# Per-group table stores, a group-pipelined batch-norm tail with the mean folded into the affine step, and a fused compare-and-count in the prologue search

A Trainium2 kernel in raw Bass, reviewed for correctness before it was run.

## The reference

~~~python
import numpy as np
import jax
import jax.numpy as jnp
def _softmax(x, axis=-1):
    return jax.nn.softmax(x, axis=axis)
def _gelu(x):
    return jax.nn.gelu(x, approximate=True)
def _silu(x):
    return jax.nn.silu(x)
def _sigmoid(x):
    return jax.nn.sigmoid(x)
def _layernorm(x, axis=-1, eps=1e-05):
    m = jnp.mean(x, axis=axis, keepdims=True)
    v = jnp.var(x, axis=axis, keepdims=True)
    return (x - m) / jnp.sqrt(v + eps)
def _scatter_add(tgt, idx, src, axis=0):
    return tgt.at[idx].add(src)
def _segment_sum(src, seg, n):
    return jax.ops.segment_sum(src, seg, n)
kernel_name = 'mk_gnn_preln_d2_gnn_r16_6fbc54'
def setup_inputs(seed: int=0):
    np.random.seed(seed)
    _w = jnp.asarray
    def _rec_inputs():
        import jax
        import jax.numpy as jnp
        _gk = jax.random.key(seed)
        x = -0.000202 + 1 * jax.random.normal(jax.random.fold_in(_gk, 1), (6250, 64), jnp.float32)
        src = jax.random.randint(jax.random.fold_in(_gk, 2), (200000,), 0, 6250, jnp.int32)
        dst = jax.random.randint(jax.random.fold_in(_gk, 3), (200000,), 0, 6250, jnp.int32)
        _o = jnp.argsort(dst, stable=True)
        src = src[_o]
        dst = dst[_o]
        edge_attr_16 = 0.000312547 + 1.00004 * jax.random.normal(jax.random.fold_in(_gk, 11), (200000, 16), jnp.float32)
        return (x, src, dst, edge_attr_16)
    x, src, dst, edge_attr_16 = _rec_inputs()
    def _L0_gnn_setup():
        import jax, jax.numpy as jnp
        import numpy as np
        N = 6250
        E = 62500
        C = 64
        H = 4
        O = C // H
        NEG_SLOPE = 0.2
        def _gatv2_layer(x, src, dst, Wl, Wr, a, b):
            xl = (x @ Wl).reshape(N, H, O)
            xr = (x @ Wr).reshape(N, H, O)
            s = jax.nn.leaky_relu(xl[src] + xr[dst], NEG_SLOPE)
            e = jnp.einsum('eho,ho->eh', s, a)
            m = jax.ops.segment_max(e, dst, num_segments=N)
            ex = jnp.exp(e - m[dst])
            denom = jax.ops.segment_sum(ex, dst, num_segments=N)
            alpha = ex / (denom[dst] + 1e-16)
            out = jax.ops.segment_sum(xl[src] * alpha[:, :, None], dst, num_segments=N)
            return out.reshape(N, H * O) + b
        key = jax.random.key(seed)
        ks = jax.random.split(key, 14)
        x = jax.random.normal(ks[0], (N, C), dtype=jnp.float32)
        edge_index = jax.random.randint(ks[1], (2, E), 0, N, dtype=jnp.int64)
        s = 1.0 / np.sqrt(C)
        params = {}
        for l in range(3):
            params[f'Wl{l + 1}'] = jax.random.normal(ks[2 + 4 * l], (C, H * O), dtype=jnp.float32) * s
            params[f'Wr{l + 1}'] = jax.random.normal(ks[3 + 4 * l], (C, H * O), dtype=jnp.float32) * s
            params[f'a{l + 1}'] = jax.random.normal(ks[4 + 4 * l], (H, O), dtype=jnp.float32) * s
            params[f'b{l + 1}'] = jnp.zeros((H * O,), dtype=jnp.float32)
        return {'x': x, 'edge_index': edge_index, **params}
    _L0_gnn_all = _L0_gnn_setup()
    _L0_gnn_in = {k: v for k, v in _L0_gnn_all.items() if k in ('Wl1', 'Wr1', 'a1', 'b1', 'Wl2', 'Wr2', 'a2', 'b2', 'Wl3', 'Wr3', 'a3', 'b3')}
    del _L0_gnn_all
    def _L1_gnn_setup():
        import jax, jax.numpy as jnp
        import numpy as np
        N_NODES = 3125
        N_EDGES = 62500
        IN_SIZE = 64
        OUT_SIZE = 64
        EDGE_DIM = 16
        BN_EPS = 1e-05
        GIN_EPS = 0.0
        key = jax.random.key(seed)
        ks = jax.random.split(key, 10)
        s = 1.0 / np.sqrt(IN_SIZE)
        return {'x': jax.random.normal(ks[0], (N_NODES, IN_SIZE), dtype=jnp.float32), 'edge_index': jax.random.randint(ks[1], (2, N_EDGES), 0, N_NODES, dtype=jnp.int64), 'edge_attr': jax.random.normal(ks[2], (N_EDGES, EDGE_DIM), dtype=jnp.float32), 'W_edge': jax.random.uniform(ks[3], (IN_SIZE, EDGE_DIM), jnp.float32, -s, s), 'b_edge': jnp.zeros((IN_SIZE,), jnp.float32), 'W1': jax.random.uniform(ks[4], (OUT_SIZE, IN_SIZE), jnp.float32, -s, s), 'b1': jnp.zeros((OUT_SIZE,), jnp.float32), 'gamma': jnp.ones((OUT_SIZE,), jnp.float32), 'beta': jnp.zeros((OUT_SIZE,), jnp.float32), 'W2': jax.random.uniform(ks[5], (OUT_SIZE, OUT_SIZE), jnp.float32, -1.0 / np.sqrt(OUT_SIZE), 1.0 / np.sqrt(OUT_SIZE)), 'b2': jnp.zeros((OUT_SIZE,), jnp.float32)}
    _L1_gnn_all = _L1_gnn_setup()
    _L1_gnn_in = {k: v for k, v in _L1_gnn_all.items() if k in ('W_edge', 'b_edge', 'W1', 'b1', 'gamma', 'beta', 'W2', 'b2')}
    del _L1_gnn_all
    return {'x': x, 'src': src, 'dst': dst, 'edge_attr_16': edge_attr_16, 'L0_gnn_Wl1': _L0_gnn_in['Wl1'], 'L0_gnn_Wr1': _L0_gnn_in['Wr1'], 'L0_gnn_a1': _L0_gnn_in['a1'], 'L0_gnn_b1': _L0_gnn_in['b1'], 'L0_gnn_Wl2': _L0_gnn_in['Wl2'], 'L0_gnn_Wr2': _L0_gnn_in['Wr2'], 'L0_gnn_a2': _L0_gnn_in['a2'], 'L0_gnn_b2': _L0_gnn_in['b2'], 'L0_gnn_Wl3': _L0_gnn_in['Wl3'], 'L0_gnn_Wr3': _L0_gnn_in['Wr3'], 'L0_gnn_a3': _L0_gnn_in['a3'], 'L0_gnn_b3': _L0_gnn_in['b3'], 'L1_gnn_W_edge': _L1_gnn_in['W_edge'], 'L1_gnn_b_edge': _L1_gnn_in['b_edge'], 'L1_gnn_W1': _L1_gnn_in['W1'], 'L1_gnn_b1': _L1_gnn_in['b1'], 'L1_gnn_gamma': _L1_gnn_in['gamma'], 'L1_gnn_beta': _L1_gnn_in['beta'], 'L1_gnn_W2': _L1_gnn_in['W2'], 'L1_gnn_b2': _L1_gnn_in['b2']}
def reference(x, src, dst, edge_attr_16, L0_gnn_Wl1, L0_gnn_Wr1, L0_gnn_a1, L0_gnn_b1, L0_gnn_Wl2, L0_gnn_Wr2, L0_gnn_a2, L0_gnn_b2, L0_gnn_Wl3, L0_gnn_Wr3, L0_gnn_a3, L0_gnn_b3, L1_gnn_W_edge, L1_gnn_b_edge, L1_gnn_W1, L1_gnn_b1, L1_gnn_gamma, L1_gnn_beta, L1_gnn_W2, L1_gnn_b2):
    import jax
    import jax.numpy as jnp
    def _L0_gnn_ref(x, edge_index, Wl1, Wr1, a1, b1, Wl2, Wr2, a2, b2, Wl3, Wr3, a3, b3):
        import jax, jax.numpy as jnp
        import numpy as np
        N = 6250
        E = 62500
        C = 64
        H = 4
        O = C // H
        NEG_SLOPE = 0.2
        def _gatv2_layer(x, src, dst, Wl, Wr, a, b):
            xl = (x @ Wl).reshape(N, H, O)
            xr = (x @ Wr).reshape(N, H, O)
            s = jax.nn.leaky_relu(xl[src] + xr[dst], NEG_SLOPE)
            e = jnp.einsum('eho,ho->eh', s, a)
            m = jax.ops.segment_max(e, dst, num_segments=N)
            ex = jnp.exp(e - m[dst])
            denom = jax.ops.segment_sum(ex, dst, num_segments=N)
            alpha = ex / (denom[dst] + 1e-16)
            out = jax.ops.segment_sum(xl[src] * alpha[:, :, None], dst, num_segments=N)
            return out.reshape(N, H * O) + b
        src, dst = (edge_index[0], edge_index[1])
        h = jax.nn.relu(_gatv2_layer(x, src, dst, Wl1, Wr1, a1, b1))
        h = jax.nn.relu(_gatv2_layer(h, src, dst, Wl2, Wr2, a2, b2))
        h = _gatv2_layer(h, src, dst, Wl3, Wr3, a3, b3)
        return h
    def _L1_gnn_ref(x, edge_index, edge_attr, W_edge, b_edge, W1, b1, gamma, beta, W2, b2):
        import jax, jax.numpy as jnp
        import numpy as np
        N_NODES = 3125
        N_EDGES = 62500
        IN_SIZE = 64
        OUT_SIZE = 64
        EDGE_DIM = 16
        BN_EPS = 1e-05
        GIN_EPS = 0.0
        src = edge_index[0]
        dst = edge_index[1]
        ea = edge_attr @ W_edge.T + b_edge
        msg = jax.nn.relu(x[src] + ea)
        agg = jax.ops.segment_sum(msg, dst, num_segments=x.shape[0])
        h = (1.0 + GIN_EPS) * x + agg
        h = h @ W1.T + b1
        mean = jnp.mean(h, axis=0)
        var = jnp.var(h, axis=0)
        h = gamma * (h - mean) * jax.lax.rsqrt(var + BN_EPS) + beta
        h = jax.nn.relu(h)
        return h @ W2.T + b2
    edge_index = jnp.stack([src, dst])
    h = jnp.maximum(_layernorm(x, axis=-1), 0.0)
    x = x + _L0_gnn_ref(h, edge_index, L0_gnn_Wl1, L0_gnn_Wr1, L0_gnn_a1, L0_gnn_b1, L0_gnn_Wl2, L0_gnn_Wr2, L0_gnn_a2, L0_gnn_b2, L0_gnn_Wl3, L0_gnn_Wr3, L0_gnn_a3, L0_gnn_b3)
    h = jnp.maximum(_layernorm(x, axis=-1), 0.0)
    x = x + _L1_gnn_ref(h, edge_index, edge_attr_16, L1_gnn_W_edge, L1_gnn_b_edge, L1_gnn_W1, L1_gnn_b1, L1_gnn_gamma, L1_gnn_beta, L1_gnn_W2, L1_gnn_b2)
    return x
_drawn_inputs = setup_inputs
def setup_inputs(seed=0):
    import zlib
    import numpy as np
    out = dict(_drawn_inputs(seed))
    spreads = {'L0_gnn_b1': (0.0, 0.1),
     'L0_gnn_b2': (0.0, 0.1),
     'L0_gnn_b3': (0.0, 0.1),
     'L1_gnn_b_edge': (0.0, 0.1),
     'L1_gnn_b1': (0.0, 2.0),
     'L1_gnn_gamma': (1.0, 0.2),
     'L1_gnn_beta': (0.0, 0.1),
     'L1_gnn_b2': (0.0, 0.1)}
    factors = {'L0_gnn_Wr1': 200.0,
     'L0_gnn_a1': 2.777,
     'L0_gnn_Wr2': 200.0,
     'L0_gnn_a2': 64.0,
     'L0_gnn_Wr3': 200.0,
     'L0_gnn_a3': 200.0}
    for name, (base, spread) in spreads.items():
        noise = np.random.default_rng([zlib.crc32(name.encode()), seed]).standard_normal(out[name].shape)
        drawn = base * np.exp(spread * noise) if base else spread * noise
        out[name] = jnp.asarray(drawn.astype(out[name].dtype))
    for name, factor in factors.items():
        out[name] = (out[name] * factor).astype(out[name].dtype)
    return out
~~~

## The kernel before

This version passed the check below.

Parts that the change does not touch are left out, as marked.

~~~python
from contextlib import ExitStack
import numpy as np
import concourse.bass as bass
from concourse import mybir
ALU = mybir.AluOpType
ACT = mybir.ActivationFunctionType
AX = mybir.AxisListType
F32 = mybir.dt.float32
BF16 = mybir.dt.bfloat16
I16 = mybir.dt.int16
I32 = mybir.dt.int32
P = 128
N, C, H, O = 6250, 64, 4, 16
E, KE = 200000, 16
LAYERS = 3
G = 16
J = 1568
TURNS = J // G
PAIRS = TURNS // 2
GE = 3
GD = G - GE
EP = P * J
B = 49
NB = P * B
GB = 7
GROUPS = B // GB
EC = GE * P
ROUND = 1.5 * 2.0 ** 23
G1 = G + 1
HO = O + 1
V = H * HO
ROW = V + H
SR = 196
SROWS = EP // SR
ZERO_ROW = EP
NEG = -1.0e38
EPS = 1e-5
SLOPE = 0.2
LAST_PAD = N - (P - 1) * B
def build(nc, t):
    with ExitStack() as ctx:
        def sb(name, shape, dt=F32):
            return ctx.enter_context(nc.sbuf_tensor("sb_" + name, shape, dt))
        def sem(name):
            return ctx.enter_context(nc.semaphore(name))
        def two(name):
            return [sem(f"{name}{k}") for k in range(2)]
        xl_table = nc.dram_tensor("xl_table", (NB, C), F32, kind="Internal").ap()
        xr_table = nc.dram_tensor("xr_table", (NB, C), F32, kind="Internal").ap()
        marks = nc.dram_tensor("marks", (EP + NB, C), F32, kind="Internal").ap()
        state_rows = nc.dram_tensor("state_rows", (EP + 1 + P, ROW), F32, kind="Internal").ap()
        agg_rows = nc.dram_tensor("agg_rows", (EP + 1 + P, C), F32, kind="Internal").ap()
        splitters = nc.dram_tensor("splitters", (SROWS,), I32, kind="Internal").ap()
        ranks = nc.dram_tensor("ranks", (1 + NB,), I32, kind="Internal").ap()
        codes = nc.dram_tensor("codes", (TURNS + 2, EC), I16, kind="Internal").ap()
# ... lines 56 to 60 left out
        XL = sb("XL", [P, B, C])
        XR = sb("XR", [P, B, C])
# ... lines 63 to 148 left out
        pe_code = lr[0:TURNS].rearrange("p g c -> p (g c)")[:, 0:EC // 2].bitcast(I16)
        pe_src_r = lr[:].rearrange("p g c -> p (g c)")[:, EC:EC + TURNS * GE].bitcast(I32)
        src_r_flat = src_r[:].rearrange("p n a -> p (n a)")
        v_heads = v_in[:].rearrange("p (h o) g -> p h o g", h=H)
        v_lin = v_in[:, 0:C, :]
        lin_run = s_run[:, 0:C, :]
        zT = wide[0:C, 0:NB]
        uT = wide[0:C, NB:2 * NB]
        pG = ctx.enter_context(nc.psum_tensor("pG", [P, 2 * GE, 512], F32))
        pT, pP = pG[:, 0:2, :], pG[:, 2:4, :]
        pE = ctx.enter_context(nc.psum_tensor("pE", [P, 1024], F32))
        hT = xl[0:C, 0].rearrange("p g c -> p (g c)")[:, 0:GB * P].rearrange("p (i q) -> p i q", i=GB)
        bn = sb("bn", [C, 8])
        s_x, s_const, s_dst, s_weights = sem("x_in"), sem("constants_in"), sem("dst_in"), sem("weights_in")
        s_zero, s_filled, s_wblk0 = sem("zeros_ready"), sem("tables_zeroed"), sem("w_blk_zeroed")
        s_wblk = sem("w_blk_in")
        s_pro = sem("dve_prologue_steps")
        s_std = sem("std_ready")
        s_split, s_split_out, s_split_in = sem("splitters_cut"), sem("splitters_out"), sem("splitters_in")
        s_srow = sem("search_rows_found")
        s_searched = [sem(f"searched{g}") for g in range(GROUPS)]
        s_rank, s_rank_out, s_rank_in = sem("ranks_ready"), sem("ranks_out"), sem("ranks_in")
        s_index, s_masks = sem("node_edges_known"), sem("masks_ready")
        s_contT = sem("cont_turned")
        s_h = sem("h_ready")
        s_hT, s_hTc, s_pp, s_xlxr = sem("h_turned"), sem("hT_copied"), sem("xlxr_product"), sem("xlxr_copied")
        s_tab_l, s_tab_r = sem("xl_table_out"), sem("xr_table_out")
        s_marked, s_xr_first = sem("marks_scattered"), sem("xr_first_in")
        s_start = sem("runs_started")
# ... lines 178 to 191 left out
        s_rarg, s_rexp, s_rsc, s_rback = sem("run_args"), sem("run_exps"), sem("run_scans"), sem("run_carries_back")
        s_local, s_marg, s_mexp = sem("local_in"), sem("mend_args"), sem("mend_exps")
        s_mend, s_mended = sem("mend_ready"), sem("rows_mended")
        s_ends = sem("dve_run_end_steps")
        s_nrow = [sem(f"node_rows_in{g}") for g in range(GROUPS)]
        s_node = sem("dve_node_steps")
        s_attr, s_ea, s_ea_used = two("attr_in"), two("ea_ready"), sem("ea_used")
        s_lin, s_lin_relu = sem("lin_sum_ready"), sem("lin_relu_ready")
        s_gin = sem("dve_gin_steps")
        s_z, s_zT, s_zTc = sem("z_ready"), sem("z_turned"), sem("zT_copied")
        s_u, s_uc, s_sq, s_bnstd, s_bnp, s_y = (sem(n) for n in (
            "u_product", "u_copied", "u_squared", "bn_std_ready", "bn_params", "y_ready"))
        s_o, s_final, s_result = sem("o_product"), sem("final_ready"), sem("result_out")
        def chain(eng, signal, base=0):
            count = [0]
            def done(ins):
                count[0] += 1
                ins.then_inc(signal, 1)
            def last():
                eng.wait_ge(signal, base + count[0])
            return done, last, count
        K_TURN, K_ENDS, K_NODE, K_LIN = 6, 11, 4 * GROUPS, 3
        block = ctx.enter_context(nc.Block())
        @block.sync
        def _(sp):
# ... lines 217 to 220 left out
            sp.dma_start(ident[:, :], t["identity"]).then_inc(s_const, 16)
            sp.dma_start(node_no[:, :], t["node_no"]).then_inc(s_const, 16)
            sp.dma_start(run_no[:, :], t["run_no"]).then_inc(s_const, 16)
            sp.dma_start(code_no[:, :], t["code_no"]).then_inc(s_const, 16)
# ... lines 225 to 229 left out
            sp.wait_ge(s_split_out, 16)
            sp.dma_start(split_all, splitters.partition_broadcast(P)).then_inc(s_split_in, 16)
            sp.dma_start(w_gat[:, :], t["w_gat"]).then_inc(s_weights, 16)
            sp.dma_start(a_all[:, :], t["a_rows"].partition_broadcast(P)).then_inc(s_weights, 16)
            sp.dma_start(b_all[:, :], t["b_rows"].partition_broadcast(P)).then_inc(s_weights, 16)
            sp.dma_start(w1t[:, :], t["w1_t"]).then_inc(s_weights, 16)
            sp.dma_start(w2t[:, :], t["w2_t"]).then_inc(s_weights, 16)
            sp.dma_start(cols[:, 0:3], t["channel_cols"]).then_inc(s_weights, 16)
            sp.dma_start(be_all[:, :], t["b_edge"].partition_broadcast(P)).then_inc(s_weights, 16)
            sp.dma_start(b2_all[:, :], t["b2"].partition_broadcast(P)).then_inc(s_weights, 16)
# ... lines 240 to 264 left out
                sp.dma_start(code[k], codes[bass.ds(turn + 2, 1), :].rearrange("a e -> (a e)").partition_broadcast(P)
                             ).then_inc(s_code[k], 16)
                sp.wait_ge(s_xl[k], use * (16 * GD))
                sp.dma_start(idx[:, k, :], t["src_edges"][:, bass.ds(turn * G, G)]).then_inc(s_idx[k], 16)
                if marked:
                    sp.wait_ge(s_turned[k], use)
                    sp.dma_start(mark[:, k].rearrange("p g c -> p (g c)"),
                                 marks_runs[:, bass.ds(turn * (G * C), G * C)]).then_inc(s_mark[k], 16)
                else:
                    sp.wait_ge(s_ea[k], use - LAYERS * PAIRS)
                    sp.dma_start(attr[:, k, :], t["attr_t"][bass.ds(turn, 1)].rearrange("a p q -> (a p) q")).then_inc(s_attr[k], 16)
            with sp.Fori(0, LAYERS) as l:
                sp.wait_ge(s_xlxr, (l + 1) * GROUPS)
                sp.dma_start(xl_table.rearrange("(p b) c -> p (b c)", p=P), XL[:].rearrange("p b c -> p (b c)")).then_inc(s_tab_l, 16)
                sp.dma_start(xr_table.rearrange("(p b) c -> p (b c)", p=P), XR[:].rearrange("p b c -> p (b c)")).then_inc(s_tab_r, 16)
                sp.wait_ge(s_marked, (l + 1) * (16 * B))
                sp.sem_inc(s_passed, 1)
                with sp.Fori(0, PAIRS) as i:
                    for k in range(2):
                        turn_loads(l * PAIRS + i, 2 * i + k, k, True)
            sp.wait_ge(s_gin, K_LIN)
            sp.dma_start(xl_table.rearrange("(p b) c -> p (b c)", p=P), XL[:].rearrange("p b c -> p (b c)")).then_inc(s_tab_l, 16)
            with sp.Fori(0, PAIRS) as i:
                for k in range(2):
                    turn_loads(i + LAYERS * PAIRS, 2 * i + k, k, False)
            result = t["out"].rearrange("(p b) c -> p b c", p=P)
            for g in range(GROUPS):
                sl = slice(g * GB, (g + 1) * GB)
                sp.wait_ge(s_final, g + 1)
                sp.dma_start(result[:, sl, :], XR[:, sl, :]).then_inc(s_result, 16)
            sp.wait_ge(s_result, 16 * GROUPS)
        @block.gpsimd
        def _(pool):
            def gather(dst, table, index):
                return pool.indirect_dma_start(out=dst, out_offset=None, in_=table,
                                               in_offset=bass.IndirectOffsetOnAxis(ap=index, axis=0))
            def scatter(table, index, src):
                return pool.indirect_dma_start(out=table, out_offset=bass.IndirectOffsetOnAxis(ap=index, axis=0),
                                               in_=src, in_offset=None)
            for g in range(GROUPS):
                pool.wait_ge(s_srow, g + 1)
                for b in range(g * GB, (g + 1) * GB):
                    gather(searched_i[:, b, :], t["dst_rows"], search_row[:, b:b + 1]).then_inc(s_searched[g], 16)
            pool.wait_ge(s_filled, 16 * (4 + J // B))
            pool.wait_ge(s_index, 1)
            def turn_gathers(use, k):
                pool.wait_ge(s_used[k], use)
                pool.wait_ge(s_idx[k], (use + 1) * 16)
                pool.sem_inc(s_passed, 1)
                for j in range(GD):
                    gather(xl[:, k, j, :], xl_table, idx[:, k, j:j + 1]).then_inc(s_xl[k], 16)
            with pool.Fori(0, LAYERS) as l:
                for g in range(GROUPS):
                    pool.wait_ge(s_xlxr, l * GROUPS + (g + 1))
                    pool.sem_inc(s_passed, 1)
                    for b in range(g * GB, (g + 1) * GB):
                        scatter(marks, first_edge[:, b:b + 1], XR[:, b, :]).then_inc(s_marked, 16)
                pool.wait_ge(s_tab_r, (l + 1) * 16)
                pool.wait_ge(s_tab_l, (l + 1) * 16)
                pool.sem_inc(s_passed, 1)
                gather(xr_first[:, :], xr_table, run_first[:, 0:1]).then_inc(s_xr_first, 16)
                with pool.Fori(0, PAIRS) as i:
                    for k in range(2):
                        turn_gathers(l * PAIRS + i, k)
                pool.wait_ge(s_stored[0], (l + 1) * (16 * PAIRS))
                pool.wait_ge(s_stored[1], (l + 1) * (16 * PAIRS))
                pool.sem_inc(s_passed, 1)
                gather(local[:, :], state_rows, run_row[:, 0:1]).then_inc(s_local, 16)
                pool.wait_ge(s_mend, l + 1)
                pool.sem_inc(s_passed, 1)
                scatter(state_rows, mend_row[:, 0:1], mend[:, :]).then_inc(s_mended, 16)
                pool.wait_ge(s_mended, (l + 1) * 16)
                pool.sem_inc(s_passed, 1)
                for g in range(GROUPS):
                    for b in range(g * GB, (g + 1) * GB):
                        gather(node_rows[:, b, :], state_rows, last_edge[:, b:b + 1]).then_inc(s_nrow[g], 16)
            pool.wait_ge(s_tab_l, (LAYERS + 1) * 16)
            with pool.Fori(0, PAIRS) as i:
                for k in range(2):
                    turn_gathers(i + LAYERS * PAIRS, k)
            pool.wait_ge(s_stored[0], (LAYERS + 1) * (16 * PAIRS))
            pool.wait_ge(s_stored[1], (LAYERS + 1) * (16 * PAIRS))
            gather(local[:, 0:C], agg_rows, run_row[:, 0:1]).then_inc(s_local, 16)
            pool.wait_ge(s_mend, LAYERS + 1)
            scatter(agg_rows, mend_row[:, 0:1], mend[:, 0:C]).then_inc(s_mended, 16)
            pool.wait_ge(s_mended, (LAYERS + 1) * 16)
            for g in range(GROUPS):
                for b in range(g * GB, (g + 1) * GB):
                    gather(node_rows[:, b, 0:C], agg_rows, last_edge[:, b:b + 1]).then_inc(s_nrow[g], 16)
# ... lines 354 to 356 left out
        def _(pe):
# ... lines 358 to 363 left out
            def pe_gather(use, k):
# ... lines 365 to 367 left out
                for a in range(GE):
                    for m in range(GB):
                        for part in range(3):
                            product = pe.matmul(pG[:, k * GE + a, 0:GB * C], one_hot[k][:, m, a * P:(a + 1) * P],
                                                xl_part[part][:, m * GB * C:(m + 1) * GB * C],
                                                start=(m == 0 and part == 0), stop=(m == GB - 1 and part == 2))
                product.then_inc(s_pg[k], 1)
            with pe.Fori(0, LAYERS) as l:
                for g in range(GROUPS):
# ... lines 377 to 379 left out
                    for i in range(GB):
                        product = pe.transpose(place(pT, i)[0:C, :], h[:, g * GB + i, :], ident[:, :])
                    product.then_inc(s_hT, 1)
                    pe.wait_ge(s_hTc, l * GROUPS + (g + 1))
                    pe.wait_ge(s_xlxr, l * GROUPS + g)
                    pe.sem_inc(s_passed, 1)
                    for i in range(GB):
                        product = pe.matmul(place(pP, i), hT[:, i, :], w_gat[:, bass.ds(l * (2 * C), 2 * C)], start=True, stop=True)
                    product.then_inc(s_pp, 1)
                pe.wait_ge(s_parts, (l + 1) * GROUPS)
                pe.sem_inc(s_passed, 1)
# ... lines 391 to 399 left out
                pe.transpose(pP[:, 0, 0:V], rs[0:V, 0:P], ident[0:V, 0:V])
                pe.transpose(pP[:, 0, P:P + V], rm[0:V, 0:P], ident[0:V, 0:V]).then_inc(s_rback, 1)
            pe.wait_ge(s_wblk, 16 * 8)
            pe.wait_ge(s_parts, (LAYERS + 1) * GROUPS)
            pe.sem_inc(s_passed, 1)
            with pe.Fori(0, PAIRS) as i:
                for k in range(2):
# ... lines 407 to 410 left out
                    for q in range(2):
                        product = pe.matmul(pE[:, q * 512:(q + 1) * 512], attr[:, k, q * P:(q + 1) * P], w_blk[:, :],
                                        start=True, stop=True)
                    product.then_inc(s_ea[k], 1)
            pe.wait_ge(s_fin, LAYERS + 1)
            pe.transpose(pT[0:C, 0, 0:P], fin_s[:, 0:C], ident[:, :]).then_inc(s_finT, 1)
            pe.wait_ge(s_rsc, LAYERS + 1)
            pe.transpose(pP[:, 0, 0:C], rs[0:C, 0:P], ident[0:C, 0:C]).then_inc(s_rback, 1)
            for g in range(GROUPS):
                pe.wait_ge(s_z, g + 1)
                if g:
                    pe.wait_ge(s_zTc, g)
                for i in range(GB):
                    product = pe.transpose(place(pT, i)[0:C, :], h[:, g * GB + i, :], ident[:, :])
                product.then_inc(s_zT, 1)
            pe.wait_ge(s_zTc, GROUPS)
            for q in range(0, B, 4):
                n = min(4, B - q) * P
                k = (q // 4) % 2
                if q >= 8:
                    pe.wait_ge(s_uc, q // 4 - 1)
                pe.matmul(pP[0:C, k, 0:n], w1t[:, :], zT[:, q * P:q * P + n], start=True, stop=True).then_inc(s_u, 1)
            pe.wait_ge(s_y, 1)
            for g in range(GROUPS):
                if g:
                    pe.wait_ge(s_final, g)
                for i in range(GB):
                    b = g * GB + i
                    product = pe.matmul(pT[:, i // 4, (i % 4) * P:(i % 4) * P + C], zT[:, b * P:(b + 1) * P], w2t[:, :],
                                    start=True, stop=True)
                product.then_inc(s_o, 1)
        @block.scalar
        def _(act):
            def copy(out, in_):
                return act.activation(out, in_, ACT.Copy)
            act.wait_ge(s_std, 1)
            act.activation(stat[:, 2, :], stat[:, 1, :], ACT.Sqrt).then_inc(s_std, 1)
            def spread(turn_all, turn, width, use_neg):
                act.wait_ge(s_xr, turn_all)
                copy(same_c[:, :, :], same[:, bass.ds(turn, 1), :].to_broadcast([P, width, G1])).then_inc(s_same, 1)
                if use_neg:
                    act.wait_ge(s_farg, turn_all)
                    copy(neg_h[:, :, :], neg[:, bass.ds(turn, 1), :].to_broadcast([P, H, G1])).then_inc(s_neg, 1)
            def hand_out(all_before, stored, turn, k, table, rows, attention):
                act.wait_ge(s_sums, all_before)
# ... lines 456 to 470 left out
            def attention_turn(l, i, k, first=False):
# ... lines 472 to 488 left out
                act.activation(f_all[:].rearrange("p (h o) g -> p h o g", h=H)[:, :, :, 1:G1],
                               f_arg[:].unsqueeze(2).to_broadcast([P, H, HO, G]), ACT.Exp).then_inc(s_f, 1)
            with act.Fori(0, LAYERS) as l:
                for g in range(GROUPS):
# ... lines 493 to 496 left out
                    for half, (lo, n) in enumerate(((0, 4), (4, 3))):
                        both = pP[:, half, 0:n * P].rearrange("p (i q) -> p i q", i=n)
                        copy(XL[:, g * GB + lo:g * GB + lo + n, :], both[:, :, 0:C])
                        last_ = copy(XR[:, g * GB + lo:g * GB + lo + n, :], both[:, :, C:2 * C])
                    last_.then_inc(s_xlxr, 1)
                act.wait_ge(s_masks, 1)
                act.wait_ge(s_start, l + 1)
# ... lines 504 to 516 left out
            def linear_turn(i, k, first=False):
# ... lines 518 to 520 left out
                first_rows(use, k)
                spread_same = same[:, bass.ds(turn, 1), :].to_broadcast([P, C, G1])
                act.wait_ge(s_sums, turn_all)
                copy(same_c[:, :, :], spread_same).then_inc(s_same, 1)
                act.wait_ge(s_lin, turn + 1)
                act.activation(v_lin[:, :, 1:G1], s[:].rearrange("p g c -> p c g"), ACT.Relu).then_inc(s_lin_relu, 1)
                if not first:
                    hand_out(turn_all, (use + k - 1) * 16, turn - 1, 1 - k, agg_runs, C, False)
            act.wait_ge(s_gin, K_LIN + 1)
            linear_turn(0, 0, first=True)
            linear_turn(0, 1)
            with act.Fori(1, PAIRS) as i:
                for k in range(2):
                    linear_turn(i, k)
            hand_out((LAYERS + 1) * TURNS, (LAYERS + 1) * (16 * PAIRS) - 16, TURNS - 1, 1, agg_runs, C, False)
            for g in range(GROUPS):
                act.wait_ge(s_zT, g + 1)
                copy(zT[:, g * GB * P:(g * GB + 4) * P], pT[0:C, 0, :])
                copy(zT[:, (g * GB + 4) * P:(g + 1) * GB * P], pT[0:C, 1, 0:3 * P]).then_inc(s_zTc, 1)
            for q in range(0, B, 4):
                n = min(4, B - q) * P
                act.wait_ge(s_u, q // 4 + 1)
                act.activation(uT[:, q * P:q * P + n], pP[0:C, (q // 4) % 2, 0:n], ACT.Identity, bias=cols[:, 0:1]).then_inc(s_uc, 1)
            act.wait_ge(s_sq, 1)
            act.activation(zT, uT, ACT.Square).then_inc(s_sq, 1)
            act.wait_ge(s_bnstd, 1)
            act.activation(bn[:, 5:6], bn[:, 4:5], ACT.Sqrt).then_inc(s_bnstd, 1)
            act.wait_ge(s_bnp, 1)
            act.activation(zT, uT, ACT.Relu, bias=cols[:, 2:3], scale=bn[:, 7:8]).then_inc(s_y, 1)
        @block.vector
        def _(dve):
            tt, ts, cp, red = dve.tensor_tensor, dve.tensor_scalar, dve.tensor_copy, dve.tensor_reduce
            def over(ap, n):
                return ap.unsqueeze(len(ap.shape)).to_broadcast(list(ap.shape) + [n])
            def blocks(ap, n):
                return ap.unsqueeze(1).to_broadcast([P, n] + list(ap.shape[1:]))
            done, last, steps = chain(dve, s_pro)
            def layernorm(dst, src, std_before, done, last):
                done(red(stat[:, 0, :], src, AX.X, ALU.add)); last()
                done(ts(stat[:, 0, :], stat[:, 0, :], 1.0 / C, None, ALU.mult)); last()
                done(tt(XL[:], src, over(stat[:, 0, :], C), ALU.subtract)); last()
                done(tt(dst, XL[:], XL[:], ALU.mult)); last()
                done(red(stat[:, 1, :], dst, AX.X, ALU.add)); last()
                ts(stat[:, 1, :], stat[:, 1, :], 1.0 / C, EPS, ALU.mult, ALU.add).then_inc(s_std, 1)
                dve.wait_ge(s_std, std_before + 2)
                done(dve.reciprocal(stat[:, 3, :], stat[:, 2, :])); last()
                done(tt(dst, XL[:], over(stat[:, 3, :], C), ALU.mult)); last()
            dve.memset(node_rows[:], 0.0).then_inc(s_zero, 1)
            dve.memset(w_blk[:], 0.0).then_inc(s_wblk0, 1)
# ... lines 570 to 587 left out
            cp(cont_in[:, 0, :], run_f[:, 1:2].to_broadcast([P, P]))
            cp(cont_in[:, 1, :], run_f[:, 2:3].to_broadcast([P, P])).then_inc(s_contT, 1)
            done(tt(split_hit[:, 0:SROWS], dst_i[:, 0:SROWS], run_f[:, 0:1].to_broadcast([P, SROWS]), ALU.is_equal)); last()
            done(red(run_f[:, 4:5], split_hit[:, 0:SROWS], AX.X, ALU.add)); last()
# ... lines 592 to 601 left out
            done(tt(run_f[:, 5:6], run_f[:, 5:6], run_f[:, 6:7], ALU.mult)); last()
            done(tt(run_f[:, 6:7], run_f[:, 4:5], run_no[:, 1:2], ALU.subtract)); last()
            done(tt(run_f[:, 6:7], run_f[:, 6:7], run_f[:, 5:6], ALU.mult)); last()
            done(tt(mend_row[:, :], run_f[:, 6:7], run_no[:, 1:2], ALU.add)); last()
            dve.wait_ge(s_contT, 2)
            done(cp(cont[:, :], pT[:, 0, 0:P])); last()
            done(tt(cont[:, :], cont[:, :], pT[:, 0, P:2 * P], ALU.is_equal)); last()
            ts(cont_neg[:, :], cont[:, :], -NEG, NEG, ALU.mult, ALU.add).then_inc(s_contT, 1)
            dve.wait_ge(s_src, 32)
            for n_i, tmp, out in ((pe_src, pe_tmp, pe_code), (pe_src_r, src_r_flat, src_r_flat)):
                done(ts(tmp, n_i, 1.0 / GB, -3.0 / GB, ALU.mult, ALU.add)); last()
                done(ts(tmp, tmp, ROUND, None, ALU.add)); last()
                if out is pe_code:
                    ts(out, tmp, -ROUND, None, ALU.add).then_inc(s_code_cut, 1)
                else:
                    done(ts(tmp, tmp, -ROUND, -float(GB), ALU.add, ALU.mult)); last()
                    done(tt(out, tmp, n_i, ALU.add)); last()
            dve.wait_ge(s_split_in, 16)
            for g in range(GROUPS):
                for b in range(g * GB, (g + 1) * GB):
                    done(tt(split_hit, split_all, node_no[:, b:b + 1].to_broadcast([P, SROWS]), ALU.is_le)); last()
                    done(red(ranks_f[:, 0, b:b + 1], split_hit, AX.X, ALU.add)); last()
                part = ranks_f[:, 0, g * GB:(g + 1) * GB]
                done(ts(part, part, float(SROWS - 1), None, ALU.min)); last()
                cp(search_row[:, g * GB:(g + 1) * GB], part).then_inc(s_srow, 1)
            dve.wait_ge(s_x, 16)
            layernorm(h[:], x[:], 0, done, last)
            ts(h[:], h[:], 0.0, None, ALU.max).then_inc(s_h, GROUPS)
            for g in range(GROUPS):
                sl = slice(g * GB, (g + 1) * GB)
                dve.wait_ge(s_searched[g], 16 * GB)
                done(tt(searched[:, sl, :], searched_i[:, sl, :], over(node_no[:, sl], SR), ALU.is_le)); last()
                done(red(ranks_f[:, 1, sl], searched[:, sl, :], AX.X, ALU.add)); last()
            done(ts(ranks_f[:, 0, :], ranks_f[:, 0, :], float(SR), None, ALU.mult)); last()
            done(tt(ranks_f[:, 0, :], ranks_f[:, 0, :], ranks_f[:, 1, :], ALU.add)); last()
            cp(ranks_i[:, 1, :], ranks_f[:, 3, :])
            cp(ranks_i[:, 0, :], ranks_f[:, 0, :]).then_inc(s_rank, 1)
            dve.wait_ge(s_rank_in, 16)
            done(cp(ranks_f[:, 1, :], ranks_i[:, 1, :])); last()
            done(tt(ranks_f[:, 2, :], ranks_f[:, 0, :], ranks_f[:, 1, :], ALU.is_equal)); last()
            done(ts(ranks_f[:, 3, :], ranks_f[:, 0, :], -1.0, float(ZERO_ROW + 1), ALU.mult, ALU.add)); last()
            done(tt(ranks_f[:, 3, :], ranks_f[:, 3, :], ranks_f[:, 2, :], ALU.mult)); last()
            done(tt(ranks_f[:, 0, :], ranks_f[:, 0, :], ranks_f[:, 3, :], ALU.add)); last()
# ... lines 645 to 647 left out
            done(tt(ranks_f[:, 3, :], ranks_f[:, 3, :], ranks_f[:, 2, :], ALU.mult)); last()
            tt(first_edge[:, :], ranks_f[:, 1, :], ranks_f[:, 3, :], ALU.add).then_inc(s_index, 1)
            dve.wait_ge(s_index, 1)
            dve.sem_inc(s_masks, 1)
# ... lines 652 to 676 left out
            def cut_parts(g, base):
# ... lines 678 to 683 left out
                done(tt(left[:, 1, :], left[:, 0, :], xl_part[1][:, sl], ALU.subtract)); last()
                cp(xl_part[2][:, sl], left[:, 1, :]).then_inc(s_parts, 1)
            def attention_turn(l, i, k):
                use = l * PAIRS + i
# ... lines 688 to 692 left out
                dve.tensor_tensor_scan(xr_out[:].rearrange(flat3), same_c[:].rearrange(flat3), xr_in[:].rearrange(flat3),
                                       0.0, ALU.mult, ALU.add).then_inc(s_xr, 1)
                pick_rows(use, 2 * i + k, turn_all, k)
                dve.wait_ge(s_xr, turn_all + 1)
# ... lines 697 to 705 left out
                done(dve.tensor_tensor_scan(m_run[:].rearrange(flat3), neg_h[:].rearrange(flat3), e_in[:].rearrange(flat3),
                                            0.0, ALU.add, ALU.max)); last()
                tt(w_arg[:], e_in[:, :, 1:G1], m_run[:, :, 1:G1], ALU.subtract).then_inc(s_warg, 1)
                done(tt(f_arg[:], m_run[:, :, 0:G], m_run[:, :, 1:G1], ALU.subtract)); last()
                tt(f_arg[:], f_arg[:], neg_h[:, :, 1:G1], ALU.add).then_inc(s_farg, 1)
                dve.wait_ge(s_w, turn_all + 1)
                tt(v_heads[:, :, 0:O, 1:G1].rearrange("p h o g -> p g h o"),
                   xl[:, k].rearrange("p g (h o) -> p g h o", h=H),
                   over(v_heads[:, :, O, 1:G1].rearrange("p h g -> p g h"), O), ALU.mult).then_inc(s_used[k], 1)
                dve.wait_ge(s_used[k], use + 1)
                dve.wait_ge(s_f, turn_all + 1)
                dve.tensor_tensor_scan(s_run[:].rearrange(flat3), f_all[:].rearrange(flat3), v_in[:].rearrange(flat3),
                                       0.0, ALU.mult, ALU.add).then_inc(s_sums, 1)
                dve.wait_ge(s_sums, turn_all + 1)
                return steps[0]
            for k in range(2):
                build_one_hot(0, k)
            with dve.Fori(0, LAYERS) as l:
                for g in range(GROUPS):
                    dve.wait_ge(s_xlxr, l * GROUPS + (g + 1))
                    cut_parts(g, l * (4 * GROUPS))
                dve.wait_ge(s_xr_first, (l + 1) * 16)
# ... lines 728 to 743 left out
                done(tt(ra[0:V, 0, :], ra[0:V, 0, :], cont_neg[0:V, :], ALU.add)); last()
                tt(ra[0:V, 1, :], pT[0:V, 0, P:2 * P], rm[0:V, 1:P + 1], ALU.subtract).then_inc(s_rarg, 1)
                dve.wait_ge(s_rexp, l + 1)
                done(tt(rt[0:V, :], rt[0:V, :], pT[0:V, 0, 0:P], ALU.mult)); last()
                dve.tensor_tensor_scan(rs[0:V, 1:P + 1], rf[0:V, :], rt[0:V, :], 0.0, ALU.mult, ALU.add).then_inc(s_rsc, 1)
                dve.wait_ge(s_rback, l + 1)
                done(cp(carry_in[:], pP[:, 0, 0:2 * P].rearrange("p (a v) -> p a v", a=2)[:, :, 0:V])); last()
# ... lines 751 to 754 left out
                tt(mw_h[:, 0], over(local[:, V:ROW], HO), mm[:], ALU.subtract)
                tt(mw_h[:, 1], carried_m, mm[:], ALU.subtract).then_inc(s_marg, 1)
                dve.wait_ge(s_mexp, l + 1)
                done(tt(mw[:, 0, :], mw[:, 0, :], local[:, 0:V], ALU.mult))
# ... lines 759 to 764 left out
                for g in range(GROUPS):
# ... lines 766 to 774 left out
                    done(tt(h[:, sl, :], h[:, sl, :], blocks(b_all[:, bass.ds(l * C, C)], GB), ALU.add)); last()
                    ts(h[:, sl, :], h[:, sl, :], floor_all[:, bass.ds(l, 1)], None, ALU.max).then_inc(s_h, 1)
                assert steps[0] == K_NODE, steps[0]
            dve.wait_ge(s_h, (LAYERS + 1) * GROUPS)
            done, last, steps = chain(dve, s_pro, prologue_steps)
            done(tt(x[:], x[:], h[:], ALU.add)); last()
            layernorm(h[:], x[:], 2, done, last)
            ts(h[:], h[:], 0.0, None, ALU.max).then_inc(s_gin, 1)
            dve.wait_ge(s_gin, 1)
            tt(XL[:], h[:], blocks(be_all[:, :], B), ALU.add).then_inc(s_gin, 1)
            tt(x[:], x[:], blocks(b2_all[:, :], B), ALU.add).then_inc(s_gin, 1)
            dve.wait_ge(s_gin, K_LIN)
# ... lines 787 to 790 left out
            def linear_turn(i, k):
# ... lines 792 to 808 left out
                dve.tensor_tensor_scan(lin_run.rearrange(flat3), same_c[:].rearrange(flat3), v_lin.rearrange(flat3),
                                       0.0, ALU.mult, ALU.add).then_inc(s_sums, 1)
                dve.wait_ge(s_sums, turn_all + 1)
            with dve.Fori(0, PAIRS) as i:
                for k in range(2):
                    linear_turn(i, k)
            cp(fin_s[:, 0:C], lin_run[:, :, G]).then_inc(s_fin, 1)
            dve.wait_ge(s_finT, LAYERS + 1)
            dve.tensor_tensor_scan(rs[0:C, 1:P + 1], cont[0:C, :], pT[0:C, 0, 0:P], 0.0, ALU.mult, ALU.add).then_inc(s_rsc, 1)
            dve.wait_ge(s_rback, LAYERS + 1)
            dve.wait_ge(s_local, (LAYERS + 1) * 16)
            tt(mend[:, 0:C], local[:, 0:C], pP[:, 0, 0:C], ALU.add).then_inc(s_mend, 1)
            for g in range(GROUPS):
                sl = slice(g * GB, (g + 1) * GB)
                dve.wait_ge(s_nrow[g], (LAYERS + 1) * (16 * GB))
                tt(h[:, sl, :], h[:, sl, :], node_rows[:, sl, 0:C], ALU.add).then_inc(s_z, 1)
            u3 = uT.rearrange("c (b q) -> c b q", b=B)
            z3 = zT.rearrange("c (b q) -> c b q", b=B)
            def node_sum(col, v3):
                done(red(bn[:, col:col + 1], v3[:, :, 0:P - 1], AX.XY, ALU.add))
                done(red(bn[:, col + 1:col + 2], v3[:, 0:LAST_PAD, P - 1], AX.X, ALU.add)); last()
                done(tt(bn[:, col:col + 1], bn[:, col:col + 1], bn[:, col + 1:col + 2], ALU.add)); last()
            dve.wait_ge(s_uc, (B + 3) // 4)
            dve.wait_ge(s_weights, 16 * 8)
            node_sum(0, u3)
            done(ts(bn[:, 2:3], bn[:, 0:1], 1.0 / N, None, ALU.mult)); last()
            ts(uT, uT, bn[:, 2:3], None, ALU.subtract).then_inc(s_sq, 1)
            dve.wait_ge(s_sq, 2)
            node_sum(0, z3)
            ts(bn[:, 4:5], bn[:, 0:1], 1.0 / N, EPS, ALU.mult, ALU.add).then_inc(s_bnstd, 1)
            dve.wait_ge(s_bnstd, 2)
            done(dve.reciprocal(bn[:, 6:7], bn[:, 5:6])); last()
            tt(bn[:, 7:8], bn[:, 6:7], cols[:, 1:2], ALU.mult).then_inc(s_bnp, 1)
            for g in range(GROUPS):
                dve.wait_ge(s_o, g + 1)
                for half, (lo, n) in enumerate(((0, 4), (4, 3))):
                    sl = slice(g * GB + lo, g * GB + lo + n)
                    ins = tt(XR[:, sl, :], pT[:, half, 0:n * P].rearrange("p (i q) -> p i q", i=n)[:, :, 0:C], x[:, sl, :], ALU.add)
                ins.then_inc(s_final, 1)
def kernel(**inputs):
    import concourse.bacc as bacc
    from concourse.bass_utils import run_bass_kernel_spmd
    nc = bacc.Bacc("TRN2", target_bir_lowering=False, num_devices=1)
    arr = {k: np.asarray(v) for k, v in inputs.items()}
    x_nodes = np.zeros((NB, C), np.float32)
# ... lines 854 to 864 left out
    data = {
# ... lines 866 to 884 left out
        "pick_no": np.tile(np.arange(GB, dtype=np.float32), (P, 1)),
# ... lines 886 to 890 left out
    t = {k: nc.dram_tensor(k, v.shape, mybir.dt.from_np(v.dtype), kind="ExternalInput").ap() for k, v in data.items()}
    t["out"] = nc.dram_tensor("out", (NB, C), F32, kind="ExternalOutput").ap()
# ... lines 893 to 896 left out
~~~

## The change

The change shortens the serial stretches of the kernel. The xl and xr tables are stored group by group as the projections leave PSUM. In the last layer the transpose, the first linear product, the square and the final ReLU are all pipelined by node group, and the separate mean-subtraction pass over `uT` is replaced by biases on the activations. The splitter search counts its hits with `accum_out` in the comparing instruction instead of a second reduction.

~~~diff
--- before.py
+++ after.py
@@ -157,9 +157,10 @@
         pG = ctx.enter_context(nc.psum_tensor("pG", [P, 2 * GE, 512], F32))
         pT, pP = pG[:, 0:2, :], pG[:, 2:4, :]
         pE = ctx.enter_context(nc.psum_tensor("pE", [P, 1024], F32))
         hT = xl[0:C, 0].rearrange("p g c -> p (g c)")[:, 0:GB * P].rearrange("p (i q) -> p i q", i=GB)
-        bn = sb("bn", [C, 8])
+        bn = sb("bn", [C, 10])
+        group_sum = sb("group_sum", [C, GROUPS + 1])
         s_x, s_const, s_dst, s_weights = sem("x_in"), sem("constants_in"), sem("dst_in"), sem("weights_in")
         s_zero, s_filled, s_wblk0 = sem("zeros_ready"), sem("tables_zeroed"), sem("w_blk_zeroed")
         s_wblk = sem("w_blk_in")
         s_pro = sem("dve_prologue_steps")
@@ -200,8 +201,9 @@
         s_gin = sem("dve_gin_steps")
         s_z, s_zT, s_zTc = sem("z_ready"), sem("z_turned"), sem("zT_copied")
         s_u, s_uc, s_sq, s_bnstd, s_bnp, s_y = (sem(n) for n in (
             "u_product", "u_copied", "u_squared", "bn_std_ready", "bn_params", "y_ready"))
+        s_mean = sem("mean_ready")
         s_o, s_final, s_result = sem("o_product"), sem("final_ready"), sem("result_out")
         def chain(eng, signal, base=0):
             count = [0]
             def done(ins):
@@ -273,11 +275,13 @@
                 else:
                     sp.wait_ge(s_ea[k], use - LAYERS * PAIRS)
                     sp.dma_start(attr[:, k, :], t["attr_t"][bass.ds(turn, 1)].rearrange("a p q -> (a p) q")).then_inc(s_attr[k], 16)
             with sp.Fori(0, LAYERS) as l:
-                sp.wait_ge(s_xlxr, (l + 1) * GROUPS)
-                sp.dma_start(xl_table.rearrange("(p b) c -> p (b c)", p=P), XL[:].rearrange("p b c -> p (b c)")).then_inc(s_tab_l, 16)
-                sp.dma_start(xr_table.rearrange("(p b) c -> p (b c)", p=P), XR[:].rearrange("p b c -> p (b c)")).then_inc(s_tab_r, 16)
+                for g in range(GROUPS):
+                    sl = slice(g * GB, (g + 1) * GB)
+                    sp.wait_ge(s_xlxr, l * GROUPS + (g + 1))
+                    sp.dma_start(xl_table.rearrange("(p b) c -> p b c", p=P)[:, sl, :], XL[:, sl, :]).then_inc(s_tab_l, 16)
+                    sp.dma_start(xr_table.rearrange("(p b) c -> p b c", p=P)[:, sl, :], XR[:, sl, :]).then_inc(s_tab_r, 16)
                 sp.wait_ge(s_marked, (l + 1) * (16 * B))
                 sp.sem_inc(s_passed, 1)
                 with sp.Fori(0, PAIRS) as i:
                     for k in range(2):
@@ -318,10 +322,10 @@
                     pool.wait_ge(s_xlxr, l * GROUPS + (g + 1))
                     pool.sem_inc(s_passed, 1)
                     for b in range(g * GB, (g + 1) * GB):
                         scatter(marks, first_edge[:, b:b + 1], XR[:, b, :]).then_inc(s_marked, 16)
-                pool.wait_ge(s_tab_r, (l + 1) * 16)
-                pool.wait_ge(s_tab_l, (l + 1) * 16)
+                pool.wait_ge(s_tab_r, (l + 1) * (16 * GROUPS))
+                pool.wait_ge(s_tab_l, (l + 1) * (16 * GROUPS))
                 pool.sem_inc(s_passed, 1)
                 gather(xr_first[:, :], xr_table, run_first[:, 0:1]).then_inc(s_xr_first, 16)
                 with pool.Fori(0, PAIRS) as i:
                     for k in range(2):
@@ -337,9 +341,9 @@
                 pool.sem_inc(s_passed, 1)
                 for g in range(GROUPS):
                     for b in range(g * GB, (g + 1) * GB):
                         gather(node_rows[:, b, :], state_rows, last_edge[:, b:b + 1]).then_inc(s_nrow[g], 16)
-            pool.wait_ge(s_tab_l, (LAYERS + 1) * 16)
+            pool.wait_ge(s_tab_l, 16 * (LAYERS * GROUPS + 1))
             with pool.Fori(0, PAIRS) as i:
                 for k in range(2):
                     turn_gathers(i + LAYERS * PAIRS, k)
             pool.wait_ge(s_stored[0], (LAYERS + 1) * (16 * PAIRS))
@@ -422,23 +426,23 @@
                     pe.wait_ge(s_zTc, g)
                 for i in range(GB):
                     product = pe.transpose(place(pT, i)[0:C, :], h[:, g * GB + i, :], ident[:, :])
                 product.then_inc(s_zT, 1)
-            pe.wait_ge(s_zTc, GROUPS)
-            for q in range(0, B, 4):
-                n = min(4, B - q) * P
-                k = (q // 4) % 2
-                if q >= 8:
-                    pe.wait_ge(s_uc, q // 4 - 1)
-                pe.matmul(pP[0:C, k, 0:n], w1t[:, :], zT[:, q * P:q * P + n], start=True, stop=True).then_inc(s_u, 1)
-            pe.wait_ge(s_y, 1)
-            for g in range(GROUPS):
+                pe.wait_ge(s_zTc, g + 1)
+                if g:
+                    pe.wait_ge(s_uc, g)
+                for half, (lo, n) in enumerate(((0, 4), (4, 3))):
+                    product = pe.matmul(pP[0:C, half, 0:n * P], w1t[:, :], zT[:, (g * GB + lo) * P:(g * GB + lo + n) * P],
+                                        start=True, stop=True)
+                product.then_inc(s_u, 1)
+            for g in range(GROUPS):
+                pe.wait_ge(s_y, g + 1)
                 if g:
                     pe.wait_ge(s_final, g)
                 for i in range(GB):
                     b = g * GB + i
                     product = pe.matmul(pT[:, i // 4, (i % 4) * P:(i % 4) * P + C], zT[:, b * P:(b + 1) * P], w2t[:, :],
-                                    start=True, stop=True)
+                                        start=True, stop=True)
                 product.then_inc(s_o, 1)
         @block.scalar
         def _(act):
             def copy(out, in_):
@@ -536,18 +540,23 @@
             for g in range(GROUPS):
                 act.wait_ge(s_zT, g + 1)
                 copy(zT[:, g * GB * P:(g * GB + 4) * P], pT[0:C, 0, :])
                 copy(zT[:, (g * GB + 4) * P:(g + 1) * GB * P], pT[0:C, 1, 0:3 * P]).then_inc(s_zTc, 1)
-            for q in range(0, B, 4):
-                n = min(4, B - q) * P
-                act.wait_ge(s_u, q // 4 + 1)
-                act.activation(uT[:, q * P:q * P + n], pP[0:C, (q // 4) % 2, 0:n], ACT.Identity, bias=cols[:, 0:1]).then_inc(s_uc, 1)
-            act.wait_ge(s_sq, 1)
-            act.activation(zT, uT, ACT.Square).then_inc(s_sq, 1)
+                act.wait_ge(s_u, g + 1)
+                for half, (lo, n) in enumerate(((0, 4), (4, 3))):
+                    last_ = act.activation(uT[:, (g * GB + lo) * P:(g * GB + lo + n) * P], pP[0:C, half, 0:n * P],
+                                           ACT.Identity, bias=cols[:, 0:1])
+                last_.then_inc(s_uc, 1)
+            act.wait_ge(s_mean, 1)
+            for g in range(GROUPS):
+                sl = slice(g * GB * P, (g + 1) * GB * P)
+                act.activation(zT[:, sl], uT[:, sl], ACT.Square, bias=bn[:, 2:3]).then_inc(s_sq, 1)
             act.wait_ge(s_bnstd, 1)
             act.activation(bn[:, 5:6], bn[:, 4:5], ACT.Sqrt).then_inc(s_bnstd, 1)
             act.wait_ge(s_bnp, 1)
-            act.activation(zT, uT, ACT.Relu, bias=cols[:, 2:3], scale=bn[:, 7:8]).then_inc(s_y, 1)
+            for g in range(GROUPS):
+                sl = slice(g * GB * P, (g + 1) * GB * P)
+                act.activation(zT[:, sl], uT[:, sl], ACT.Relu, bias=bn[:, 8:9], scale=bn[:, 7:8]).then_inc(s_y, 1)
         @block.vector
         def _(dve):
             tt, ts, cp, red = dve.tensor_tensor, dve.tensor_scalar, dve.tensor_copy, dve.tensor_reduce
             def over(ap, n):
@@ -618,10 +627,10 @@
                     done(tt(out, tmp, n_i, ALU.add)); last()
             dve.wait_ge(s_split_in, 16)
             for g in range(GROUPS):
                 for b in range(g * GB, (g + 1) * GB):
-                    done(tt(split_hit, split_all, node_no[:, b:b + 1].to_broadcast([P, SROWS]), ALU.is_le)); last()
-                    done(red(ranks_f[:, 0, b:b + 1], split_hit, AX.X, ALU.add)); last()
+                    done(ts(split_hit, split_all, node_no[:, b:b + 1], 0.0, ALU.is_le, ALU.add,
+                            accum_out=ranks_f[:, 0, b:b + 1])); last()
                 part = ranks_f[:, 0, g * GB:(g + 1) * GB]
                 done(ts(part, part, float(SROWS - 1), None, ALU.min)); last()
                 cp(search_row[:, g * GB:(g + 1) * GB], part).then_inc(s_srow, 1)
             dve.wait_ge(s_x, 16)
@@ -823,23 +832,25 @@
                 dve.wait_ge(s_nrow[g], (LAYERS + 1) * (16 * GB))
                 tt(h[:, sl, :], h[:, sl, :], node_rows[:, sl, 0:C], ALU.add).then_inc(s_z, 1)
             u3 = uT.rearrange("c (b q) -> c b q", b=B)
             z3 = zT.rearrange("c (b q) -> c b q", b=B)
-            def node_sum(col, v3):
-                done(red(bn[:, col:col + 1], v3[:, :, 0:P - 1], AX.XY, ALU.add))
-                done(red(bn[:, col + 1:col + 2], v3[:, 0:LAST_PAD, P - 1], AX.X, ALU.add)); last()
-                done(tt(bn[:, col:col + 1], bn[:, col:col + 1], bn[:, col + 1:col + 2], ALU.add)); last()
-            dve.wait_ge(s_uc, (B + 3) // 4)
+            def node_sum(v3, ready):
+                for g in range(GROUPS):
+                    dve.wait_ge(ready, g + 1)
+                    done(red(group_sum[:, g:g + 1], v3[:, g * GB:(g + 1) * GB, 0:P - 1], AX.XY, ALU.add))
+                done(red(group_sum[:, GROUPS:], v3[:, 0:LAST_PAD, P - 1], AX.X, ALU.add)); last()
+                done(red(bn[:, 0:1], group_sum[:, :], AX.X, ALU.add)); last()
             dve.wait_ge(s_weights, 16 * 8)
-            node_sum(0, u3)
-            done(ts(bn[:, 2:3], bn[:, 0:1], 1.0 / N, None, ALU.mult)); last()
-            ts(uT, uT, bn[:, 2:3], None, ALU.subtract).then_inc(s_sq, 1)
-            dve.wait_ge(s_sq, 2)
-            node_sum(0, z3)
+            node_sum(u3, s_uc)
+            ts(bn[:, 2:3], bn[:, 0:1], -1.0 / N, None, ALU.mult).then_inc(s_mean, 1)
+            dve.wait_ge(s_mean, 1)
+            node_sum(z3, s_sq)
             ts(bn[:, 4:5], bn[:, 0:1], 1.0 / N, EPS, ALU.mult, ALU.add).then_inc(s_bnstd, 1)
             dve.wait_ge(s_bnstd, 2)
             done(dve.reciprocal(bn[:, 6:7], bn[:, 5:6])); last()
-            tt(bn[:, 7:8], bn[:, 6:7], cols[:, 1:2], ALU.mult).then_inc(s_bnp, 1)
+            done(tt(bn[:, 7:8], bn[:, 6:7], cols[:, 1:2], ALU.mult)); last()
+            done(tt(bn[:, 9:10], bn[:, 7:8], bn[:, 2:3], ALU.mult)); last()
+            tt(bn[:, 8:9], bn[:, 9:10], cols[:, 2:3], ALU.add).then_inc(s_bnp, 1)
             for g in range(GROUPS):
                 dve.wait_ge(s_o, g + 1)
                 for half, (lo, n) in enumerate(((0, 4), (4, 3))):
                     sl = slice(g * GB + lo, g * GB + lo + n)
~~~

## The check

The check is the build for the chip, then a run in the instruction-level simulator with its race detector on. The run must end, and the outputs must be finite and agree with the reference within bounds. The ways it can end:

A. it passes
B. a data race: two accesses to the same memory (SBUF, PSUM or DRAM) that nothing orders, a PSUM bank conflict among them
C. a semaphore race: a wait that different increments can meet, or an increment or clear that is not ordered with a wait and can change what the wait sees
D. deadlock or hang: instructions wait on each other for ever, whether the build finds the cycle, the simulator stops, or the run times out
E. NaN or inf turns up in an output or on the way
F. wrong values: finite, but they differ from the reference by more than the check allows
G. a read of memory that was never written or still holds another tile's data, or an access out of bounds
H. the build refuses the kernel: no space, an operand or instruction that the hardware rules do not allow, or a check of the builder such as low-precision accumulation
I. the chip stops the program with an error

## The review, before the run

**Table stores.** SP now waits `l * GROUPS + (g + 1)` on `s_xlxr` and stores slice `sl` of XL and XR.
- ACT raises `s_xlxr` once per group, on the last of that group's copies, so the slice is complete.
- ACT then writes other groups' columns, which are disjoint.
- In DRAM, the seven stores interleave rows `p*49+b` without overlap. The unchanged `result[:, sl, :]` stores already do this concurrently.

**Counts.** Each layer adds 7·16 = 112 to each table semaphore.
- Pool waits for 112, 224 and 336, the full totals, so sharing the semaphore among stores in flight is harmless.
- The last XL store brings `s_tab_l` to 352, which equals `16 * (LAYERS * GROUPS + 1)`.
- The next layer's first store needs `s_h`, hence `s_nrow[0]`, hence every stored turn. No gather can still be reading the table.

**Batch-norm forward half.** For group g, PE transposes into pT (banks 0 and 1) and waits `s_zTc` ≥ g+1 and `s_uc` ≥ g. It then multiplies into pP (banks 2 and 3).
- ACT takes the same order: `s_zT`, copy, `s_zTc`, `s_u`, Identity, `s_uc`. There is no cycle.
- Each wait before reuse covers both halves, because the increment sits on the second instruction.
- PE's next transposes touch banks 0 and 1 while ACT reads 2 and 3.
- DVE's earlier read of pP into `mend` precedes `s_mend`, the scatter, the node gathers and `s_z`, so the first product cannot overwrite it.

**Early writes to `uT`.** This place deserves the least trust. The old `pe.wait_ge(s_zTc, GROUPS)` held all `uT` writes until every `node_rows` group had been consumed. Now `uT` group 0 is written while later node groups may still be arriving.
- That is safe only if `wide[0:C, NB:2*NB]` shares nothing with `node_rows`, `h` or `x`. The allocations are not shown.
- `node_rows` is the zero source named by `s_zero` and has its own long life, so separate storage is likely.
- Turn-time buffers are dead by the first `s_z`.

**Statistics.** `group_sum` has 8 columns. Seven come from the groups and one from the 27 valid entries of the last partition, since 6250 − 127·49 = 27. All are written before the final reduction.
- `last()` separates the partial sums from their reader. The second pass reuses them only after the first total has been read and `s_mean` waited for.
- `s_sq` is now raised by ACT alone, seven times, and waits are g+1.
- ACT overwrites `zT` with squares after all of PE's `s_u` signals. It overwrites it again only after `s_bnp`, by which time DVE's reads are over.

**Affine algebra.** bn[2] is −mean, so Square with that bias gives (u−mean)². bn[8] = bn[7]·(−mean) + beta, which reproduces the old result. Dropping the centring pass costs little in fp32 at these magnitudes. As the Trainium skill's ScalarE page states, an activation applies scale and bias before the function.

**Output half.** PE waits `s_y` ≥ g+1 and then `s_final` ≥ g before refilling pT. ACT writes only other groups of `zT` meanwhile.

**Search.** `ts(split_hit, split_all, node_no[:, b:b+1], 0.0, ALU.is_le, ALU.add, accum_out=...)` keeps the operand order of the old compare.
- With 0.0 and add, the accumulator is the hit count whether op1 acts as a second operation or as the reduction. Counts up to 1024 are exact.
- The Trainium skill's DVE operand page says accumulator reads reject int32. The code uses `ranks_f` as a float scratch tensor.
- The dtype of `node_no` is not shown. float32 is likely, and a refusal here is a small risk.
- The chain loses 49 steps. Its waits are counted from `steps`.

**Space.** There are 40 more bytes per partition and one more semaphore.

Chances: A 86%, B 4%, C 1%, D 1%, E 1%, F 2%, G 1%, H 4%, I 0%.

Forecast: A

## The result

The version passed the check.

## Which parts matter

Each of these was run through the same check:

- the change without its part at lines 277 to 323 (from `sp.wait_ge(s_xlxr, (l + 1) * GROUPS)`) of the kernel before: deadlocked ("DeadlockException: Deadlock detected! / simulate(): machine quiescent with 6 timeline(s) still parked — deadlock: /   core 0 I-1627: parked on SemWait { wait: SyncWait { sync_type: semaphore, id: 203, ant_name: Some("ea_used"), wait_mode: sem_ge_reg, wait_value: None, wait_reg: Some("PE_tmp_1624") }, receive_overhead_ns: 12 }")
- the change without its part at lines 341 to 435 (from `pool.wait_ge(s_tab_l, (LAYERS + 1) * 16)`) of the kernel before: deadlocked ("DeadlockException: Deadlock detected! / simulate(): machine quiescent with 41 timeline(s) still parked — deadlock: /   core 0 I-1689: parked on DeviceAcquire { device: Engine { engine: PE, component: WAIT_STAGE }, role: OTHER, parts: DeviceParts { mask: 65535, mode: 0 } }")
- the change without its part at lines 440 to 545 (from `start=True, stop=True)`) of the kernel before: deadlocked ("DeadlockException: Deadlock detected! / simulate(): machine quiescent with 35 timeline(s) still parked — deadlock: /   core 0 I-1692: parked on DeviceAcquire { device: Engine { engine: PE, component: WAIT_STAGE }, role: OTHER, parts: DeviceParts { mask: 65535, mode: 0 } }")

## Why

The version passed, so the run in the simulator found no race, no stuck wait and no value outside the bounds. The riskiest places hold as follows.

**Table counts.** SP now stores seven slices per layer, each adding 16, so `s_tab_l` and `s_tab_r` grow by 112 per layer. Pool waits for the full `(l + 1) * (16 * GROUPS)`. The last XL store brings `s_tab_l` to 3·112 + 16 = 352, which is `16 * (LAYERS * GROUPS + 1)`.

The run without the part at lines 277 to 323 shows how tightly the two ends are tied. With whole-table stores, `s_tab_l` ends at 4·16 = 64. In code order, Pool's wait for 352 stands before the last layer's gathers, and nothing left can raise the count to it. The report names a waiter on `ea_used`. Its register, `PE_tmp_1624`, points to PE further down the line. The lines that wait on and raise `ea_used` are left out; a likely reading is that PE waits there on DVE, which needs the gathers Pool never issues.

**The PE/ACT handshake.** Within one trip PE runs transpose, `s_zT`, `pe.wait_ge(s_zTc, g + 1)`, product, `s_u`. ACT runs copy, `s_zTc`, `act.wait_ge(s_u, g + 1)`, Identity, `s_uc`. The two sides must change together.

- *Without the part at lines 341 to 435.* PE again does all transposes before its first product.
  - ACT comes first to its stop: after group 0's copies it waits for `s_u` ≥ 1. PE gives that only after the transpose loop and `pe.wait_ge(s_zTc, GROUPS)`.
  - PE, still inside that loop, transposes group 1 and then, at g = 2, waits for `s_zTc` ≥ 2. Group 1's copies on ACT would give that, and they stand after the `s_u` wait.
  - Each holds the other, and the run deadlocked.
- *Without the part at lines 440 to 545.* ACT again copies all seven groups before its first Identity.
  - PE at g = 1 transposes, passes `s_zTc` ≥ 2, then waits for `s_uc` ≥ 1. ACT gives that only after its seven copies.
  - ACT, at group 2's copies, waits for `s_zT` ≥ 3. PE gives that in its next trip, after the `s_uc` wait.
  - This run deadlocked too.

As printed, both reports name only an instruction parked on PE's `WAIT_STAGE`, so these cycles come from reading the code.

**PSUM reuse.** Transposes use banks 0 and 1 of `pG`, and the first linear products use banks 2 and 3. `s_zTc` and `s_uc` each sit on the second of two ACT instructions, so both halves have been read before PE writes them again.

**`zT` in place.** ACT squares into `zT` only after `act.wait_ge(s_mean, 1)`. DVE raises `s_mean` after all seven `s_uc`, hence after every first product has read `zT`. The ReLU overwrites the squares only after `s_bnp`, which follows DVE's last read of them.

**Numbers.** 127·49 + 27 = 6250 entries enter the eight columns of `group_sum`. With bn[2] = −mean, Square yields (u − mean)². bn[8] = bn[7]·bn[2] + beta restores the centring. A positive `1.0 / N` in the first `ts` would have broken both (not run).

**What is not settled.** The search with `accum_out`, the new DVE sums and the grouped ReLU were not left out in any run shown. The pass does not say whether the second operator acts on elements or as the reduction, since both give the same count here. In the run without lines 341 to 435, Pool's wait falls to 64, already met in layer 0, so that wait would not hold the final gathers for the last XL store. The report shown is only the deadlock.

## On a chip

The pass leaves real DMA and engine timing open. The Trainium skill's DMA page says that transfers in flight on one semaphore can fill each other's counts, and here the table waits rest on two things: each is for the full total, and no later store on the same semaphore is issued until Pool has passed it. Nothing shown measures the accuracy of this kernel's `Sqrt` on a chip.

## The review in hindsight

The forecast was right. Two of its steps can be set against the partial runs: the count of `s_tab_l` to 352 against `16 * (LAYERS * GROUPS + 1)`, and the trace of PE's and ACT's order in one trip, ending in "There is no cycle". The three partial runs bear both out, since each breaks one side of such a pair and deadlocks.

The place named as deserving least trust, the earlier writes to `uT` while node rows are still arriving, produced no race in the passing run. The review could not close it from the code, because the allocation of `wide` is not shown, and it said so.

The `accum_out` argument was sound in form: it showed the count correct under either meaning of the second operator. The operand dtypes it left as a small risk caused no refusal.

## What to carry to other kernels

When one transfer is split into n on the same semaphore, recount every wait on it, including those after the loop, wait only for full totals, and check that no later transfer on that semaphore, unless it is ordered after the counted ones, can be in flight at the wait. In the first run above, one end without the other left a wait of 352 on a count that ends at 64.

When two engines are moved from "all groups, then all groups" to per-group handshakes, write both instruction orders side by side and walk at least the first three trips. Changing either side alone deadlocked here, by reading no later than the third group.
